# A change to a kernel

A Trainium2 kernel in Tile. Each change is traced through the code before it is run; then its result is given, and at the end why.

## The reference

~~~python
import numpy as np
import jax
import jax.numpy as jnp
def _softmax(x, axis=-1):
    return jax.nn.softmax(x, axis=axis)
def _gelu(x):
    return jax.nn.gelu(x, approximate=True)
def _silu(x):
    return jax.nn.silu(x)
def _sigmoid(x):
    return jax.nn.sigmoid(x)
def _layernorm(x, axis=-1, eps=1e-05):
    m = jnp.mean(x, axis=axis, keepdims=True)
    v = jnp.var(x, axis=axis, keepdims=True)
    return (x - m) / jnp.sqrt(v + eps)
def _scatter_add(tgt, idx, src, axis=0):
    return tgt.at[idx].add(src)
def _segment_sum(src, seg, n):
    return jax.ops.segment_sum(src, seg, n)
kernel_name = 'mk_xattn_seq_d1_seqx_r2_03d48e'
def setup_inputs(seed: int=0):
    np.random.seed(seed)
    _w = jnp.asarray
    def _rec_inputs():
        import jax
        import jax.numpy as jnp
        _rk = jax.random.key(seed)
        x = 7.22e-05 + 1 * jax.random.normal(jax.random.fold_in(_rk, 1), (4, 1024, 1024), jnp.float32)
        _lenS = 1024 - jax.random.randint(jax.random.fold_in(_rk, 7), (4,), 0, max(1, 1024 // 4) + 1, jnp.int32)
        _lenS2 = 1601 - jax.random.randint(jax.random.fold_in(_rk, 8), (4,), 0, max(1, 1601 // 4) + 1, jnp.int32)
        _ctx_2048P = jax.random.normal(jax.random.fold_in(_rk, 11), (4, 16, 1024), jnp.float32)
        _ctx_2048c = jax.random.dirichlet(jax.random.fold_in(_rk, 511), 0.3 * jnp.ones((16,), jnp.float32), (4, 1601))
        _ctx_2048t = jnp.einsum('bsk,bkd->bsd', _ctx_2048c, _ctx_2048P)
        _ctx_2048t = _ctx_2048t * jax.lax.rsqrt(jnp.mean(jnp.square(_ctx_2048t)) + 1e-12) * 0.953939
        ctx_2048 = 4.13588e-05 + 0.999923 * (_ctx_2048t + 0.3 * jax.random.normal(jax.random.fold_in(_rk, 611), (4, 1601, 1024), jnp.float32))
        _validS = jnp.arange(1024)[None, :] < _lenS[:, None]
        _validS2 = jnp.arange(1601)[None, :] < _lenS2[:, None]
        _causal = jnp.tril(jnp.ones((1024, 1024), dtype=bool))
        mask_Bx1xSxS2_ff0 = jnp.where(jnp.ones((4, 1, 1024, 1601), dtype=bool), 0.0, -1000000000.0).astype(jnp.float32)
        return (x, ctx_2048, mask_Bx1xSxS2_ff0)
    x, ctx_2048, mask_Bx1xSxS2_ff0 = _rec_inputs()
    def _L0_xattn_setup():
        import jax, jax.numpy as jnp
        import numpy as np
        H = 1024
        NH = 32
        KVH = 8
        HD = H // NH
        GROUPS = NH // KVH
        EPS = 1e-06
        B, L, S = (4, 512, 512)
        def _gqa_forward(hidden_state, encoder_hidden_state, encoder_attention_mask, Wq, bq, Wk, bk, Wv, bv, Wo, bo, gamma, beta):
            b, l, _ = hidden_state.shape
            s = encoder_hidden_state.shape[1]
            q = hidden_state @ Wq + bq
            k = encoder_hidden_state @ Wk + bk
            v = encoder_hidden_state @ Wv + bv
            q = q.reshape(b, l, KVH, GROUPS, HD).transpose(0, 2, 3, 1, 4)
            k = k.reshape(b, s, KVH, HD).transpose(0, 2, 1, 3)
            v = v.reshape(b, s, KVH, HD).transpose(0, 2, 1, 3)
            scale = 1.0 / jnp.sqrt(jnp.asarray(HD, q.dtype))
            scores = jnp.einsum('bkgld,bksd->bkgls', q, k) * scale
            scores = scores + encoder_attention_mask[:, :, None, :, :]
            attn = jax.nn.softmax(scores, axis=-1)
            out = jnp.einsum('bkgls,bksd->bkgld', attn, v)
            out = out.transpose(0, 3, 1, 2, 4).reshape(b, l, H)
            out = out @ Wo + bo
            x = out + hidden_state
            mu = jnp.mean(x, axis=-1, keepdims=True)
            var = jnp.var(x, axis=-1, keepdims=True)
            return (x - mu) * jax.lax.rsqrt(var + EPS) * gamma + beta
        key = jax.random.key(seed)
        ks = jax.random.split(key, 12)
        sd = 0.02
        return {'hidden_state': jax.random.normal(ks[0], (B, L, H), jnp.float32), 'encoder_hidden_state': jax.random.normal(ks[1], (B, S, H), jnp.float32), 'encoder_attention_mask': jnp.zeros((B, 1, L, S), jnp.float32), 'Wq': jax.random.normal(ks[2], (H, H), jnp.float32) * sd, 'bq': jnp.zeros((H,), jnp.float32), 'Wk': jax.random.normal(ks[3], (H, KVH * HD), jnp.float32) * sd, 'bk': jnp.zeros((KVH * HD,), jnp.float32), 'Wv': jax.random.normal(ks[4], (H, KVH * HD), jnp.float32) * sd, 'bv': jnp.zeros((KVH * HD,), jnp.float32), 'Wo': jax.random.normal(ks[5], (H, H), jnp.float32) * sd, 'bo': jnp.zeros((H,), jnp.float32), 'gamma': jnp.ones((H,), jnp.float32), 'beta': jnp.zeros((H,), jnp.float32)}
    _L0_xattn_all = _L0_xattn_setup()
    _L0_xattn_in = {k: v for k, v in _L0_xattn_all.items() if k in ('Wq', 'bq', 'Wk', 'bk', 'Wv', 'bv', 'Wo', 'bo', 'gamma', 'beta')}
    del _L0_xattn_all
    return {'x': x, 'ctx_2048': ctx_2048, 'mask_Bx1xSxS2_ff0': mask_Bx1xSxS2_ff0, 'L0_xattn_Wq': _L0_xattn_in['Wq'], 'L0_xattn_bq': _L0_xattn_in['bq'], 'L0_xattn_Wk': _L0_xattn_in['Wk'], 'L0_xattn_bk': _L0_xattn_in['bk'], 'L0_xattn_Wv': _L0_xattn_in['Wv'], 'L0_xattn_bv': _L0_xattn_in['bv'], 'L0_xattn_Wo': _L0_xattn_in['Wo'], 'L0_xattn_bo': _L0_xattn_in['bo'], 'L0_xattn_gamma': _L0_xattn_in['gamma'], 'L0_xattn_beta': _L0_xattn_in['beta']}
def reference(x, ctx_2048, mask_Bx1xSxS2_ff0, L0_xattn_Wq, L0_xattn_bq, L0_xattn_Wk, L0_xattn_bk, L0_xattn_Wv, L0_xattn_bv, L0_xattn_Wo, L0_xattn_bo, L0_xattn_gamma, L0_xattn_beta):
    import jax
    import jax.numpy as jnp
    def _L0_xattn_ref(hidden_state, encoder_hidden_state, encoder_attention_mask, Wq, bq, Wk, bk, Wv, bv, Wo, bo, gamma, beta):
        import jax, jax.numpy as jnp
        import numpy as np
        H = 1024
        NH = 32
        KVH = 8
        HD = H // NH
        GROUPS = NH // KVH
        EPS = 1e-06
        B, L, S = (4, 512, 512)
        def _gqa_forward(hidden_state, encoder_hidden_state, encoder_attention_mask, Wq, bq, Wk, bk, Wv, bv, Wo, bo, gamma, beta):
            b, l, _ = hidden_state.shape
            s = encoder_hidden_state.shape[1]
            q = hidden_state @ Wq + bq
            k = encoder_hidden_state @ Wk + bk
            v = encoder_hidden_state @ Wv + bv
            q = q.reshape(b, l, KVH, GROUPS, HD).transpose(0, 2, 3, 1, 4)
            k = k.reshape(b, s, KVH, HD).transpose(0, 2, 1, 3)
            v = v.reshape(b, s, KVH, HD).transpose(0, 2, 1, 3)
            scale = 1.0 / jnp.sqrt(jnp.asarray(HD, q.dtype))
            scores = jnp.einsum('bkgld,bksd->bkgls', q, k) * scale
            scores = scores + encoder_attention_mask[:, :, None, :, :]
            attn = jax.nn.softmax(scores, axis=-1)
            out = jnp.einsum('bkgls,bksd->bkgld', attn, v)
            out = out.transpose(0, 3, 1, 2, 4).reshape(b, l, H)
            out = out @ Wo + bo
            x = out + hidden_state
            mu = jnp.mean(x, axis=-1, keepdims=True)
            var = jnp.var(x, axis=-1, keepdims=True)
            return (x - mu) * jax.lax.rsqrt(var + EPS) * gamma + beta
        return _gqa_forward(hidden_state, encoder_hidden_state, encoder_attention_mask, Wq, bq, Wk, bk, Wv, bv, Wo, bo, gamma, beta)
    x = _L0_xattn_ref(x, ctx_2048, mask_Bx1xSxS2_ff0, L0_xattn_Wq, L0_xattn_bq, L0_xattn_Wk, L0_xattn_bk, L0_xattn_Wv, L0_xattn_bv, L0_xattn_Wo, L0_xattn_bo, L0_xattn_gamma, L0_xattn_beta)
    return x
_drawn_inputs = setup_inputs
def setup_inputs(seed=0):
    import zlib
    import numpy as np
    out = dict(_drawn_inputs(seed))
    spreads = {'L0_xattn_bq': (0.0, 0.8),
     'L0_xattn_bk': (0.0, 2.0),
     'L0_xattn_bv': (0.0, 0.1),
     'L0_xattn_bo': (0.0, 0.1),
     'L0_xattn_gamma': (1.0, 0.2),
     'L0_xattn_beta': (0.0, 0.1)}
    factors = {}
    for name, (base, spread) in spreads.items():
        noise = np.random.default_rng([zlib.crc32(name.encode()), seed]).standard_normal(out[name].shape)
        drawn = base * np.exp(spread * noise) if base else spread * noise
        out[name] = jnp.asarray(drawn.astype(out[name].dtype))
    for name, factor in factors.items():
        out[name] = (out[name] * factor).astype(out[name].dtype)
    return out
~~~

## The kernel

This version passes the check below.

~~~python
import heapq
from contextlib import ExitStack
import concourse.bass as bass
import concourse.tile as tile
from concourse import mybir
from concourse.masks import make_identity
from concourse._compat import with_exitstack
FP = mybir.dt.float32
I32 = mybir.dt.int32
HP = mybir.dt.float16
AF = mybir.ActivationFunctionType
ALU = mybir.AluOpType
AX = mybir.AxisListType
PSUM = bass.MemoryType.PSUM
DRAM = bass.MemoryType.DRAM
P = 128
HD = 32
G = 4
EXP_SHIFT = 10.0
X_SCALE = 16.0
W_SCALE = 256.0
V_SCALE = 64.0
Q_SCALE = 0.5
EPS = 1e-6
RSQRT_SEED = 0x5F3759DF
PAIRS = ((0, 0), (1, 0), (0, 1))
CFG = dict(LAG=5, C=4, HI=(1100, 1100), LO=(1450, 1450), NZ=4, NHL=4, NT=3, NPT=5, TL=2, ZL=2, PB=(1, 3), GAP=2, PER=(1.3, 1.3, 1.3, 1.3), CAP=1.5, BA=0.2, FEED=0.9, QA=4, OB=6, NR=3, PH=1, PL=2)
@with_exitstack
def kernel_body(ctx: ExitStack, tc: tile.TileContext, x, xT, cT, mask,
                      Wq, bq, Wk, bk, Wv, bv, Wo, bo, gamma, beta, out):
    nc = tc.nc
    B, L, D = x.shape
    S = mask.shape[2]
    KVD = Wk.shape[1]
    KV = KVD // HD
    H = KV * G
    KC = D // P
    NC = -(-S // P)
    LT = L // P
    KB = KVD // P
    LASTK = S - (NC - 1) * P
    SA = 1024
    SB = S - SA
    LH = 512 if L % 512 == 0 else L
    K_SCALE = 1.0 / (Q_SCALE * HD ** 0.5)
    UNS = 1.0 / (X_SCALE * W_SCALE)
    NQ = D // 256
    pool = lambda name, bufs, **kw: ctx.enter_context(tc.tile_pool(name=name, bufs=bufs, **kw))
    const = pool("const", 1)
    dram = pool("dram", 1, space=DRAM)
    sb = pool("sb", 2)
    sm = pool("sm", 8)
    ps_s = pool("ps_s", 2, space=PSUM)
    ps_o = pool("ps_o", CFG["PB"][0], space=PSUM)
    ps_t = pool("ps_t", CFG["PB"][1], space=PSUM)
    qd = [[dram.tile([2, 2, P, L], HP, name=f"qd_{b}_{k}") for k in range(KV // 2)] for b in range(B)]
    kd = [[dram.tile([2, P, S], HP, name=f"kd_{b}_{k}") for k in range(KB)] for b in range(B)]
    vd = [dram.tile([P, NC, KV, 2 * HD], HP, name=f"vd_{b}") for b in range(B)]
    ad = [[dram.tile([P, 2, KC, P], HP, name=f"ad_{b}_{t}") for t in range(LT)] for b in range(B)]
    wqd = [dram.tile([P, 2, KC, 256], HP, name=f"wqd_{i}") for i in range(NQ)]
    wkd = dram.tile([P, 2, 2, KC, KVD], HP, name="wkd")
    ident = const.tile([P, P], FP, name="ident")
    make_identity(nc, ident)
    bq_s = const.tile([P, KV], FP, name="bq_s")
    nc.sync.dma_start(out=bq_s, in_=bq.rearrange("(k p) -> p k", p=P))
    nc.vector.tensor_scalar_mul(bq_s, bq_s, Q_SCALE)
    bk_s = const.tile([P, KB], FP, name="bk_s")
    nc.sync.dma_start(out=bk_s, in_=bk.rearrange("(k p) -> p k", p=P))
    nc.vector.tensor_scalar_mul(bk_s, bk_s, K_SCALE)
    def bcast(src, n, name):
        t = const.tile([P, n], FP, name=name)
        nc.sync.dma_start(out=t, in_=src.rearrange("(o n) -> o n", o=1).to_broadcast([P, n]))
        return t
    bv_s = bcast(bv, KVD, "bv_s")
    nc.vector.tensor_scalar_mul(bv_s, bv_s, V_SCALE)
    bgA = const.tile([P, KC * 1024], HP, name="bgA")
    bgB = const.tile([P, KC * 1024], HP, name="bgB")
    C = CFG["C"]
    DC = NC - C
    C0 = C * P
    hls = [const.tile([P, 2, DC * P], HP, name=f"hl{i}") for i in range(CFG["NHL"])]
    for t in hls:
        nc.gpsimd.memset(t[:, :, S - C0:], 0.0)
    bo_hl = const.tile([2, D], HP, name="bo_hl")
    ones = const.tile([2, P], HP, name="ones")
    nc.gpsimd.memset(ones, W_SCALE)
    def load_bo():
        f = sb.tile([P, S], FP, tag="z", name="raw", bufs=CFG["NZ"])[:1, :D]
        nc.sync.dma_start(out=f, in_=bo.rearrange("(o n) -> o n", o=1))
        t = sb.tile([P, 2 * DC, P], HP, tag="T", name="T", bufs=CFG["NT"])[:1, :KC].rearrange("p c n -> p (c n)")
        nc.vector.tensor_scalar(bo_hl[:1], f, V_SCALE, None, ALU.mult)
        nc.vector.scalar_tensor_tensor(t, f, V_SCALE, bo_hl[:1], ALU.mult, ALU.subtract)
        nc.sync.dma_start(out=bo_hl[1:2], in_=t)
    start = [True]
    mode = [0]
    END = "end"
    now = [0]
    seq = [0]
    queues = {"act": [], "pool": [], "dve": [], "sp": []}
    def later(q, d, fn):
        if start[0]:
            fn()
        else:
            heapq.heappush(queues[q], (now[0] + d, seq[0], fn))
            seq[0] += 1
    def flush(q):
        while queues[q] and queues[q][0][0] <= now[0]:
            heapq.heappop(queues[q])[2]()
    def drain():
        while any(queues.values()):
            q = min((q for q in queues.values() if q), key=lambda q: q[0][:2])
            heapq.heappop(q)[2]()
    def split(hi, lo, raw, scale, d0, d1, open_):
        def high():
            if start[0]:
                nc.scalar.activation(hi, raw, AF.Copy, scale=scale)
            else:
                nc.gpsimd.tensor_scalar(hi, raw, scale, 1.0, ALU.mult, ALU.mult)
        def low():
            if scale == 1.0:
                nc.vector.tensor_tensor(lo, raw, hi, ALU.subtract)
            else:
                nc.vector.scalar_tensor_tensor(lo, raw, scale, hi, ALU.mult, ALU.subtract)
            open_[0] -= 1
        later("pool", d0, high)
        later("dve", d1, low)
    def pieces(src, n0, n, hl, scale):
        k = 1
        while k < KC and 2 * k * n <= (1024 if start[0] else 512):
            k *= 2
        cs = range(0, KC, k)
        open_ = [len(cs)]
        return [(src, c, k, n0, n, hl, scale, open_) for c in cs]
    def wait(open_):
        while open_[0] > 0:
            yield END
    def feed(src, c, k, n0, n, hl, scale, open_):
        if start[0]:
            t = sb.tile([P, S], FP, tag="z", name="raw", bufs=CFG["NZ"])
        else:
            t = sb.tile([P, 512], FP, tag="raw", name="raw", bufs=CFG["NR"])
        t = t[:, :k * n].rearrange("p (c n) -> p c n", c=k)
        nc.sync.dma_start(out=t, in_=src[c * P:(c + k) * P, n0:n0 + n].rearrange("(c p) n -> p c n", p=P))
        split(hl[:, 0, c:c + k, :n], hl[:, 1, c:c + k, :n], t, scale, CFG["PH"], CFG["PL"], open_)
    def feed_all(ps):
        for p in ps:
            later("sp", 0, lambda p=p: feed(*p))
            yield CFG["FEED"]
        yield from wait(ps[0][-1])
    def bg_ps():
        return ps_t.tile([P, 512], FP, tag="t", name="ps")
    def fetch(pairs):
        open_ = [len(pairs)]
        def fn(dst, src):
            nc.sync.dma_start(out=dst, in_=src)
            open_[0] -= 1
        for d, (dst, src) in enumerate(pairs):
            later("sp", d, lambda dst=dst, src=src: fn(dst, src))
        return open_
    def mm3(ps, lhs, rhs, side=(), first=True):
        n = ps.shape[1]
        side = list(side)
        every = KC // len(side) if side else KC + 1
        for c in range(KC):
            if c % every == 0 and side:
                p = side.pop(0)
                later("sp", 0, lambda p=p: feed(*p))
            for i, (u, v) in enumerate(PAIRS):
                nc.tensor.matmul(ps, lhsT=lhs(u, c), rhs=rhs(v, c),
                                 start=first and c == 0 and i == 0, stop=c == KC - 1 and i == 2)
                if c < KC - 1 or i < 2:
                    yield n / 2400
    def hilo(ps, n, bias, scale, store):
        def evac():
            t = sb.tile([P, 512], FP, tag="pt", name="pt")
            nc.scalar.activation(t[:, :n], ps[:, :n], AF.Identity, bias=bias, scale=scale)
            rest(t)
        def rest(t):
            hl = []
            def high():
                hl.append(sb.tile([P, 2, 512], HP, tag="phl", name="phl"))
                if start[0]:
                    nc.scalar.copy(hl[0][:, 0, :n], t[:, :n])
                else:
                    nc.gpsimd.tensor_scalar(hl[0][:, 0, :n], t[:, :n], 1.0, 1.0, ALU.mult, ALU.mult)
            def low():
                nc.vector.tensor_tensor(hl[0][:, 1, :n], t[:, :n], hl[0][:, 0, :n], ALU.subtract)
            later("pool", 1, high)
            later("dve", 2, low)
            later("sp", 3, lambda: store(hl[0]))
        later("act", 0, evac)
    cs = bgA.rearrange("p (s t c n) -> p s t c n", s=2, t=2, c=KC)
    xs = bgA.rearrange("p (t c n) -> p t c n", t=2, c=KC)
    wq_sl = bgB.rearrange("p (s t c n) -> p s t c n", s=2, t=2, c=KC)
    wkv = bgB.rearrange("p (w t c n) -> p w t c n", w=2, t=2, c=KC)
    wo_h = [t.rearrange("p (t c n) -> p t c n", t=2, c=KC) for t in (bgA, bgB)]
    def v_out(ps, m, b, sc):
        def evac():
            v = sb.tile([P, 512], FP, tag="pt", name="pt")[:m, :KVD]
            nc.vector.scalar_tensor_tensor(v, ps[:m, :KVD], UNS * V_SCALE, bv_s[:m], ALU.mult, ALU.add)
            v3 = v.rearrange("p (k d) -> p k d", d=HD)
            hl = []
            def high():
                hl.append(sb.tile([P, KV, 2, HD], HP, tag="phl", name="vhl"))
                if start[0]:
                    nc.scalar.copy(hl[0][:m, :, 0], v3)
                else:
                    nc.gpsimd.tensor_scalar(hl[0][:m, :, 0], v3, 1.0, 1.0, ALU.mult, ALU.mult)
            def low():
                nc.vector.tensor_tensor(hl[0][:m, :, 1], v3, hl[0][:m, :, 0], ALU.subtract)
            later("pool", 1, high)
            later("dve", 2, low)
            later("sp", 3, lambda: nc.sync.dma_start(
                out=vd[b][:m, sc], in_=hl[0][:m].rearrange("p k t d -> p k (t d)")))
        later("dve", 0, evac)
    def bg_kv(b, first=False):
        mode[0] = 0
        if first:
            for wi, w in enumerate((Wk, Wv)):
                yield from feed_all(pieces(w, 0, KVD, wkv[:, wi], W_SCALE))
            nc.sync.dma_start(out=wkd, in_=wkv)
        else:
            got = fetch([(wkv[:, w], wkd[:, w]) for w in range(2)])
        chunks = [(ci, s0, min(256, S - s0)) for ci, s0 in enumerate(range(0, S, 256))]
        todo = [pieces(cT[b], s0, n, cs[:, ci % 2], X_SCALE) for ci, s0, n in chunks]
        yield from feed_all(todo[0])
        if not first:
            yield from wait(got)
        for ci, s0, n in chunks:
            hl = cs[:, ci % 2]
            yield from wait(todo[ci][0][-1])
            nxt = todo[ci + 1] if ci + 1 < len(chunks) else []
            for kb in range(KB):
                ps = bg_ps()
                ksl = slice(kb * P, (kb + 1) * P)
                side = nxt[kb * 2:kb * 2 + 2]
                yield from mm3(ps[:, :n], lambda u, c: wkv[:, 0, u, c, ksl], lambda v, c: hl[:, v, c, :n], side)
                def store(o, kb=kb, s0=s0, n=n):
                    for u in range(2):
                        nc.sync.dma_start(out=kd[b][kb][u, :, s0:s0 + n], in_=o[:, u, :n])
                hilo(ps, n, bk_s[:, kb:kb + 1], UNS * K_SCALE, store)
                yield END
            for s1 in range(0, n, P):
                m = min(P, n - s1)
                ps = bg_ps()
                yield from mm3(ps[:m, :KVD], lambda u, c: hl[:, u, c, s1:s1 + m], lambda v, c: wkv[:, 1, v, c])
                v_out(ps, m, b, (s0 + s1) // P)
                yield END
    def bg_q(b, l0, n, first=False):
        wis = range(NQ)
        def get_w(wi):
            w = wq_sl[:, wi % 2]
            return fetch([(w[:, :, c:c + 2], wqd[wi][:, :, c:c + 2]) for c in range(0, KC, 2)])
        def wpieces(wi):
            return pieces(Wq, wi * 256, 256, wq_sl[:, wi % 2], W_SCALE)
        def keep(wi):
            later("sp", 1, lambda: nc.sync.dma_start(out=wqd[wi], in_=wq_sl[:, wi % 2]))
        if first:
            yield from feed_all(wpieces(wis[0]))
            keep(wis[0])
            got = [0]
        else:
            got = get_w(wis[0])
        yield from feed_all(pieces(xT[b], l0, n, xs, X_SCALE))
        for wi in wis:
            w = wq_sl[:, wi % 2]
            yield from wait(got)
            if first and wi != wis[0]:
                keep(wi)
            nxt = []
            if wi != wis[-1]:
                if first:
                    nxt = wpieces(wi + 1)
                    got = nxt[0][-1]
                else:
                    got = get_w(wi + 1)
            for j in range(2):
                k = wi * 2 + j
                ps = bg_ps()
                yield from mm3(ps[:, :n], lambda u, c: w[:, u, c, j * P:(j + 1) * P],
                               lambda v, c: xs[:, v, c, :n], nxt[j * 2:j * 2 + 2])
                def store(o, k=k):
                    for u in range(2):
                        nc.sync.dma_start(out=qd[b][k // 2][u, k % 2, :, l0:l0 + n], in_=o[:, u, :n])
                hilo(ps, n, bq_s[:, k:k + 1], UNS * Q_SCALE, store)
                yield END
    def o_load(b, lt):
        at = sb.tile([P, 2, KC, P], HP, tag="atl", name="atl", bufs=2)
        nc.sync.dma_start(out=at, in_=ad[b][lt])
        return at
    def y_load(b, lt):
        y = sb.tile([P, D], FP, tag="y", name="y", bufs=2)
        nc.sync.dma_start(out=y, in_=x[b, lt * P:(lt + 1) * P, :])
        return y
    def bg_os(todo):
        todo = list(todo)
        got = {}
        def load(t):
            def fn():
                got[t] = o_load(*t)
            later("sp", 0, fn)
        asked = set()
        for i, t in enumerate(todo):
            if t not in asked:
                while t not in stored:
                    yield END
                load(t)
                asked.add(t)
                for _ in range(3):
                    yield END
            while t not in got:
                yield END
            mode[0] = 1
            while i > 1 and todo[i - 2] not in finished:
                yield END
            later("sp", 0, lambda t=t: got.__setitem__((t, "y"), y_load(*t)))
            while (t, "y") not in got:
                yield END
            at, y = got[t], got[t, "y"]
            st = sm.tile([P, 2, 6], FP, tag="bn", name="bn", bufs=2)
            for n in range(2):
                sl = slice(n * 512, (n + 1) * 512)
                if n == 1 and i + 1 < len(todo) and todo[i + 1] in stored:
                    load(todo[i + 1])
                    asked.add(todo[i + 1])
                ps = bg_ps()
                nc.tensor.matmul(ps, lhsT=ones, rhs=bo_hl[:, sl], start=True, stop=False)
                yield .22
                yield from mm3(ps, lambda u, c: at[:, u, c], lambda v, c: wo_h[n][:, v, c], (), False)
                def evac(ps=ps, sl=sl, y=y):
                    nc.vector.scalar_tensor_tensor(y[:, sl], ps, 1.0 / (W_SCALE * V_SCALE), y[:, sl],
                                                   ALU.mult, ALU.add)
                later("dve", 0, evac)
                later("dve", 1, lambda n=n, sl=sl, st=st, y=y: nc.vector.bn_stats(st[:, n], y[:, sl]))
                if n == 1:
                    norm(*t, y, st)
                yield END
    def norm(b, lt, y, st):
        mv = sm.tile([P, 8], FP, tag="mv", name="mv", bufs=2)
        mean, var, v, h, r, t = (mv[:, i:i + 1] for i in range(6))
        ops = [lambda: nc.vector.bn_aggr(mv[:, 0:2], st)]
        def scaled():
            nc.vector.tensor_scalar(v, var, EPS, None, ALU.add)
            nc.vector.tensor_scalar(h, var, EPS, -0.5, ALU.add, ALU.mult)
        ops.append(scaled)
        ops.append(lambda r=r, t=t: nc.vector.tensor_scalar(t.bitcast(I32), v.bitcast(I32), 1, None,
                                                   ALU.logical_shift_right))
        ops.append(lambda r=r, t=t: nc.vector.tensor_scalar(r.bitcast(I32), t.bitcast(I32), -1, RSQRT_SEED,
                                                   ALU.mult, ALU.add))
        for _ in range(3):
            ops.append(lambda r=r, t=t: nc.vector.tensor_scalar(t, r, r, h, ALU.mult, ALU.mult))
            ops.append(lambda r=r, t=t: nc.vector.tensor_scalar(t, t, 1.5, r, ALU.add, ALU.mult))
            r, t = t, r
        for n in range(2):
            sl = slice(n * 512, (n + 1) * 512)
            ops.append(lambda sl=sl: nc.vector.scalar_tensor_tensor(
                y[:, sl], y[:, sl], mean, ga_s[:, sl], ALU.subtract, ALU.mult))
            ops.append(lambda sl=sl, r=r: nc.vector.scalar_tensor_tensor(
                y[:, sl], y[:, sl], r, be_s[:, sl], ALU.mult, ALU.add))
        d = 2
        for i, op in enumerate(ops):
            later("dve", d, op)
            d += i % 2 if i < len(ops) - 5 else 1
        def store():
            nc.sync.dma_start(out=out[b, lt * P:(lt + 1) * P, :], in_=y)
            finished.add((b, lt))
        later("sp", d, store)
    tiles = [(b, lt, h) for b in range(B) for lt in range(LT) for h in range(H)]
    kst, vst, vft, mst, qst, ost, ast, grp, acc, sums = ({} for _ in range(10))
    W = {}
    stored, finished = set(), set()
    at_done = []
    def loads(i):
        b, lt, h = tiles[i]
        k, g = divmod(h, G)
        if lt == 0 and g == 0:
            kst[b, k] = sb.tile([3 * HD, S], HP, tag="k", name="k", bufs=8)
            kb, r = k // (P // HD), k % (P // HD) * HD
            for j, u in enumerate((0, 0, 1)):
                nc.sync.dma_start(out=kst[b, k][j * HD:(j + 1) * HD], in_=kd[b][kb][u, r:r + HD])
            if k % 2 == 0:
                t = vst[b, k // 2] = sb.tile([P, NC, 2, 2 * HD], HP, tag="v", name="v", bufs=4)
                nc.sync.dma_start(out=t[:, :NC - 1], in_=vd[b][:, :NC - 1, k:k + 2])
                nc.sync.dma_start(out=t[:LASTK, NC - 1], in_=vd[b][:LASTK, NC - 1, k:k + 2])
                f = vft[b, k // 2] = sb.tile([P, C, 2, HD], FP, tag="vf", name="vf", bufs=4)
                later("pool", 3, lambda: nc.gpsimd.tensor_tensor(
                    f, t[:, :C, :, :HD], t[:, :C, :, HD:], ALU.add))
        if h == 0:
            mst[b, lt] = sb.tile([P, S], FP, tag="m", name="m")
            nc.sync.dma_start(out=mst[b, lt], in_=mask[b, lt * P:(lt + 1) * P, :])
    def load_q(i):
        b, lt, h = tiles[i]
        k = h // G
        t = qst[b, lt, k // 2] = sb.tile([3 * HD, 2 * G, P], HP, tag="q", name="q", bufs=2)
        for j, u in enumerate((0, 1, 0)):
            src = qd[b][k // 2][u].rearrange("k (g d) l -> d (k g) l", d=HD)
            nc.sync.dma_start(out=t[j * HD:(j + 1) * HD], in_=src[:, :, lt * P:(lt + 1) * P])
    def scores(i, s0, s1):
        b, lt, h = tiles[i]
        k, g = divmod(h, G)
        q, ks = qst[b, lt, k // 2][:, k % 2 * G + g], kst[b, k]
        ps = ps_s.tile([P, SA], FP, tag="s", name="ps")
        for n0 in range(s0, s1, 512):
            n = min(512, s1 - n0)
            nc.tensor.matmul(ps[:, n0 - s0:n0 - s0 + n], lhsT=q, rhs=ks[:, n0:n0 + n], start=True, stop=True)
        W[i, s0] = ps
    def ttr(i):
        b, lt, h = tiles[i]
        k, g = divmod(h, G)
        m = mst[b, lt]
        if g == 0:
            grp[b, lt, k] = sm.tile([P, 3, G], FP, tag="st", name="st", bufs=4)
        st = grp[b, lt, k]
        z = W[i, "z"] = sb.tile([P, S], FP, tag="z", name="z", bufs=CFG["NZ"])
        mx = sm.tile([P, 2], FP, tag="mx", name="mx", bufs=4)
        nc.vector.tensor_tensor_reduce(out=z[:, :SA], in0=W.pop((i, 0)), in1=m[:, :SA], scale=1.0, scalar=-3e38,
                                       op0=ALU.add, op1=ALU.max, accum_out=mx[:, 0:1])
        nc.vector.tensor_tensor_reduce(out=z[:, SA:S], in0=W.pop((i, SA))[:, :SB], in1=m[:, SA:S], scale=1.0,
                                       scalar=mx[:, 0:1], op0=ALU.add, op1=ALU.max,
                                       accum_out=mx[:, 1:2])
        nc.vector.tensor_scalar(st[:, 0, g:g + 1], mx[:, 1:2], -1.0, EXP_SHIFT, ALU.mult, ALU.add)
    def exp_hi(i):
        b, lt, h = tiles[i]
        k, g = divmod(h, G)
        st, z, hl = grp[b, lt, k], W[i, "z"], hls[i % CFG["NHL"]]
        nc.scalar.activation(z, z, AF.Exp, bias=st[:, 0, g:g + 1], accum_out=st[:, 1, g:g + 1])
        e = W[i, "hi"] = CFG["HI"][mode[0]]
        W[i, "lo"] = CFG["LO"][mode[0]]
        nc.scalar.copy(hl[:, 0, :e - C0], z[:, C0:e])
    def pool_hi(i):
        e, z, hl = W[i, "hi"], W[i, "z"], hls[i % CFG["NHL"]]
        if e < S:
            nc.gpsimd.tensor_scalar(hl[:, 0, e - C0:S - C0], z[:, e:], 1.0, 1.0, ALU.mult, ALU.mult)
    def pool_lo(i):
        e, z, hl = W[i, "lo"], W[i, "z"], hls[i % CFG["NHL"]]
        nc.gpsimd.tensor_tensor(hl[:, 1, :e - C0], z[:, C0:e], hl[:, 0, :e - C0], ALU.subtract)
    def dve_lo(i):
        e, z, hl = W[i, "lo"], W[i, "z"], hls[i % CFG["NHL"]]
        if e < S:
            nc.vector.tensor_tensor(hl[:, 1, e - C0:S - C0], z[:, e:], hl[:, 0, e - C0:S - C0], ALU.subtract)
    def turn_hl(i):
        T = W[i, "T"] = sb.tile([P, 2 * DC, P], HP, tag="T", name="T", bufs=CFG["NT"])
        nc.sync.dma_start_transpose(T, hls[i % CFG["NHL"]].rearrange("p t s -> p (t s)"))
    def turn_z(i):
        z = W[i, "z"]
        tps = W[i, "tps"] = ps_t.tile([P, C, P], FP, tag="t", name="tps")
        for c in range(C):
            nc.tensor.transpose(tps[:, c], z[:, c * P:(c + 1) * P], ident)
    def keep_pt(i):
        pt = W[i, "pt"] = sb.tile([P, C, P], FP, tag="ptp", name="ptp", bufs=CFG["NPT"])
        nc.scalar.copy(pt, W.pop((i, "tps")))
    def av32(i):
        b, lt, h = tiles[i]
        k = h // G
        f = vft[b, k // 2]
        am = ps_t.tile([P, P], FP, tag="t", name="am")
        pts = [W.pop((i - G + 1 + j, "pt")) for j in range(G)]
        for c in range(C):
            for j in range(G):
                nc.tensor.matmul(am[j * HD:(j + 1) * HD], lhsT=f[:, c, k % 2], rhs=pts[j][:, c],
                                 start=c == 0, stop=c == C - 1)
        def fn():
            ams = sums[b, lt, k] = sm.tile([P, P], FP, tag="am", name="ams", bufs=2)
            nc.scalar.copy(ams, am)
        later("act", 0, fn)
    def av16(i):
        b, lt, h = tiles[i]
        k, g = divmod(h, G)
        T = W.pop((i, "T"))
        v = vst[b, k // 2][:, :, k % 2]
        if g == 0:
            acc[b, lt, k] = ps_o.tile([P, G, 3, HD], FP, tag="acc", name="acc")
        a = acc[b, lt, k]
        for p, n in ((0, 2), (1, 1)):
            for c in range(C, NC):
                kk = P if c < NC - 1 else LASTK
                nc.tensor.matmul(a[:, g, :n], lhsT=T[:kk, p * DC + c - C], rhs=v[:kk, c, :n * HD],
                                 start=p == 0 and c == C, stop=p == 1 and c == NC - 1)
        for key in ("z", "hi", "lo"):
            W.pop((i, key))
        if g < G - 1:
            return
        nc.tensor.matmul(a[:, :, 2], lhsT=sums.pop((b, lt, k)), rhs=ident.rearrange("p (g d) -> p g d", d=HD),
                         start=True, stop=True)
        st = grp.pop((b, lt, k))
        if k % 2 == 0:
            ost[b, lt] = sb.tile([P, 2, G, HD], FP, tag="o", name="o")
        o = ost[b, lt]
        t = sm.tile([P, G, HD], FP, tag="t", name="t", bufs=1)
        def fold():
            nc.vector.reciprocal(st[:, 2], st[:, 1])
            nc.vector.tensor_reduce(t, a.rearrange("p g t d -> p g d t"), AX.X, ALU.add)
        later("dve", 0, fold)
        later("pool", 0, lambda: nc.gpsimd.tensor_tensor(
            o[:, k % 2], t, st[:, 2].unsqueeze(2).to_broadcast([P, G, HD]), ALU.mult))
        if k % 2:
            at_done.append((i + 2, b, lt, k, o))
    def turn_o(b, lt, k, o):
        if k == 1:
            ast[b, lt] = sb.tile([P, 2, KC, P], HP, tag="at", name="at", bufs=1)
        at = ast[b, lt]
        tps = ps_t.tile([P, 2, P], FP, tag="t", name="tps")
        for j in range(2):
            nc.tensor.transpose(tps[:, j], o[:, j].rearrange("p g d -> p (g d)"), ident)
        ks = slice(k - 1, k + 1)
        later("act", 0, lambda: nc.scalar.copy(at[:, 0, ks], tps))
        later("dve", 1, lambda: nc.vector.tensor_tensor(at[:, 1, ks], tps, at[:, 0, ks], ALU.subtract))
        if k == KV - 1:
            def store():
                nc.sync.dma_start(out=ad[b][lt], in_=at)
                stored.add((b, lt))
            later("sp", 1, store)
    blocks = [(l0, LH) for l0 in range(0, L, LH)]
    def run(g):
        for _ in g:
            pass
    run(bg_q(0, 0, P, True))
    run(bg_kv(0, True))
    load_bo()
    ga_s = bcast(gamma, D, "ga_s")
    be_s = bcast(beta, D, "be_s")
    start[0] = False
    def background():
        for l0, n in [(P, LH - P)] + blocks[1:]:
            if n:
                yield from bg_q(0, l0, n)
            yield ("q", l0 + n)
        todo = [(b, lt) for b in range(B - 1) for lt in range(LT)]
        for b in range(1, B):
            if b == 2:
                ready, todo = todo[:CFG["OB"]], todo[CFG["OB"]:]
                yield from bg_wo()
                yield from bg_os(ready)
            yield from bg_kv(b)
            for l0, n in blocks:
                yield from bg_q(b, l0, n)
            yield ("b", b - 1)
        yield from bg_wo()
        yield from bg_os(todo + [(B - 1, lt) for lt in range(LT)])
        yield ("all",)
    def bg_wo():
        for i in range(2):
            yield from feed_all(pieces(Wo, i * 512, 512, wo_h[i], W_SCALE))
    bg = background()
    seen = {("q", P)}
    credit = [0.0]
    hold = [0]
    def spend(limit, slot):
        used = 0.0
        if 2 * now[0] + slot < hold[0]:
            return
        while credit[0] > 0 and used < limit:
            u = next(bg, END)
            if u is END:
                hold[0] = 2 * now[0] + slot + CFG["GAP"]
                break
            if isinstance(u, tuple):
                seen.add(u)
                continue
            credit[0] -= u
            used += u
    def until(tag):
        while tag not in seen:
            u = next(bg)
            if isinstance(u, tuple):
                seen.add(u)
            drain()
        drain()
    prev = {}
    instructions = nc.cur_bb.bb.instructions
    mark = [len(instructions)]
    def chain():
        for ins in instructions[mark[0]:]:
            if ins.engine in prev:
                tc.add_manual_dep(ins, prev[ins.engine], mybir.DependencyInfo(
                    mybir.DependencyClass.NoSync, mybir.DependencyReason.DATA), reason="order")
            prev[ins.engine] = ins.name
        mark[0] = len(instructions)
    n = len(tiles)
    LAG, AHEAD, TL, ZL = CFG["LAG"], 8, CFG["TL"], CFG["ZL"]
    have = lambda i: 0 <= i < n
    i = -AHEAD
    while i < n + LAG + 6 or ("all",) not in seen or any(queues.values()):
        now[0] = i
        j = i + AHEAD
        if have(i):
            credit[0] = min(credit[0] + CFG["PER"][tiles[i][0]], CFG["CAP"])
        elif i >= n:
            credit[0] = 100.0
        if have(i):
            scores(i, 0, SA)
        if i >= 0:
            spend(CFG["BA"], 0)
        if have(i):
            scores(i, SA, S)
        if have(i - ZL):
            turn_z(i - ZL)
        if have(i - LAG):
            av16(i - LAG)
        if have(i - ZL - 1) and tiles[i - ZL - 1][2] % G == G - 1:
            av32(i - ZL - 1)
            credit[0] -= 1.2
        if at_done and at_done[0][0] <= i - LAG:
            turn_o(*at_done.pop(0)[1:])
        if i >= 0:
            spend(100.0, 1)
        if have(i):
            ttr(i)
        if have(i - 1):
            dve_lo(i - 1)
        flush("dve")
        if have(i - ZL):
            keep_pt(i - ZL)
        flush("act")
        if have(i):
            exp_hi(i)
            pool_hi(i)
        flush("pool")
        if have(i):
            pool_lo(i)
        if have(i - TL):
            turn_hl(i - TL)
        flush("sp")
        if have(j):
            b, lt, h = tiles[j]
            if h == 0 and lt == 0 and b > 0:
                until(("b", b - 1))
            loads(j)
        j = i + CFG["QA"]
        if have(j) and tiles[j][2] % 8 == 0:
            b, lt, h = tiles[j]
            if b == 0 and h == 0 and lt:
                until(("q", LH * (1 + lt * P // LH)))
            load_q(j)
        chain()
        i += 1
_NAMES = ["Wq", "bq", "Wk", "bk", "Wv", "bv", "Wo", "bo", "gamma", "beta"]
def build(nc, arrays):
    args = [nc.dram_tensor(n, a.shape, mybir.dt.from_np(a.dtype), kind="ExternalInput").ap()
            for n, a in arrays.items()]
    args.append(nc.dram_tensor("y", arrays["x"].shape, FP, kind="ExternalOutput").ap())
    with tile.TileContext(nc, schedule_with_timeline_sim=True) as tc:
        kernel_body(tc, *args)
def layout(inputs):
    import numpy as np
    x = np.ascontiguousarray(inputs["x"])
    c = np.asarray(inputs["ctx_2048"])
    mask = np.ascontiguousarray(inputs["mask_Bx1xSxS2_ff0"])
    arrays = {
        "x": x,
        "xT": np.ascontiguousarray(x.transpose(0, 2, 1)),
        "cT": np.ascontiguousarray(c.transpose(0, 2, 1)),
        "mask": mask.reshape(mask.shape[0], mask.shape[2], mask.shape[3]),
    }
    for n in _NAMES:
        arrays[n] = np.ascontiguousarray(inputs["L0_xattn_" + n])
    return arrays
def kernel(**inputs):
    import concourse.bacc as bacc
    from concourse.bass_utils import run_bass_kernel_spmd
    arrays = layout(inputs)
    nc = bacc.Bacc("TRN2", target_bir_lowering=False, num_devices=1)
    build(nc, arrays)
    r = run_bass_kernel_spmd(nc, [arrays], core_ids=[0])
    return r.results[0]["y"]
~~~

## The check

Each version is built for the chip and then run in the instruction-level simulator with its race detector on. The run must end, and the outputs must be finite and agree with the reference within bounds. A version can fail by a data race, a semaphore race, a deadlock, NaN or inf, wrong values, a read of memory that it has not written, or a refusal by the build. The simulator fills memory that was never written with NaN and refuses most reads of bytes that still belong to an earlier tile. Tile gives a tile its slot at its first write; tiles of one tag take their slots in the order in which the code first writes them, while other ready work may be reordered; a deadlock over slots is found when the kernel is built. The race detector takes semaphore waits and drains, with what follows from them, as order. Queue order serves between TensorE's matmuls and transposes, except in the row-tile case below; on another engine it does not order a compute instruction's write after an earlier compute instruction's read, whatever the distance. It also counts as data races, when nothing orders them, two engines on one PSUM bank and 32-partition quadrant, reads included; two matmuls from different row tiles of one tiling mode into one bank and quadrant; and two Pool instructions in which different Q7 cores both read or both write the same 16 partitions, the cores being counted from each operand's start partition. A wait on an engine's compute instruction covers its earlier compute instructions. Most reads of SBUF or PSUM bytes last written under another tensor's name are refused, padding included.

## Change 1, to the kernel above

~~~diff
--- before.py
+++ after.py
@@ -24,7 +24,7 @@
 EPS = 1e-6
 RSQRT_SEED = 0x5F3759DF
 PAIRS = ((0, 0), (1, 0), (0, 1))
-CFG = dict(LAG=5, C=4, HI=(1100, 1100), LO=(1450, 1450), NZ=4, NHL=4, NT=3, NPT=5, TL=2, ZL=2, PB=(1, 3), GAP=2, PER=(1.3, 1.3, 1.3, 1.3), CAP=1.5, BA=0.2, FEED=0.9, QA=4, OB=6, NR=3, PH=1, PL=2)
+CFG = dict(LAG=6, C=4, HI=(1100, 1100), LO=(1500, 1500), NZ=4, NHL=3, NT=4, NPT=5, TL=2, ZL=2, DL=2, PB=(1, 3), GAP=1, PER=(1.3, 1.3, 1.3, 1.3), CAP=1.5, BA=0.2, FEED=0.9, QA=4, OB=6, NR=3, PH=1, PL=2, SD=3)
 @with_exitstack
 def kernel_body(ctx: ExitStack, tc: tile.TileContext, x, xT, cT, mask,
                       Wq, bq, Wk, bk, Wv, bv, Wo, bo, gamma, beta, out):
@@ -53,8 +53,8 @@
     ps_s = pool("ps_s", 2, space=PSUM)
     ps_o = pool("ps_o", CFG["PB"][0], space=PSUM)
     ps_t = pool("ps_t", CFG["PB"][1], space=PSUM)
-    qd = [[dram.tile([2, 2, P, L], HP, name=f"qd_{b}_{k}") for k in range(KV // 2)] for b in range(B)]
-    kd = [[dram.tile([2, P, S], HP, name=f"kd_{b}_{k}") for k in range(KB)] for b in range(B)]
+    qd = [[dram.tile([3, 2, P, L], HP, name=f"qd_{b}_{k}") for k in range(KV // 2)] for b in range(B)]
+    kd = [dram.tile([3, KB, P, S], HP, name=f"kd_{b}") for b in range(B)]
     vd = [dram.tile([P, NC, KV, 2 * HD], HP, name=f"vd_{b}") for b in range(B)]
     ad = [[dram.tile([P, 2, KC, P], HP, name=f"ad_{b}_{t}") for t in range(LT)] for b in range(B)]
     wqd = [dram.tile([P, 2, KC, 256], HP, name=f"wqd_{i}") for i in range(NQ)]
@@ -95,6 +95,7 @@
     mode = [0]
     END = "end"
     now = [0]
+    pend = [0]
     seq = [0]
     queues = {"act": [], "pool": [], "dve": [], "sp": []}
     def later(q, d, fn):
@@ -170,49 +171,62 @@
                                  start=first and c == 0 and i == 0, stop=c == KC - 1 and i == 2)
                 if c < KC - 1 or i < 2:
                     yield n / 2400
-    def hilo(ps, n, bias, scale, store):
+    def stores(fn):
+        def go():
+            fn()
+            pend[0] -= 1
+        later("sp", CFG["SD"], go)
+    def hilo(ps, n, bias, scale, out, save=None):
+        pend[0] += 1
         def evac():
             t = sb.tile([P, 512], FP, tag="pt", name="pt")
             nc.scalar.activation(t[:, :n], ps[:, :n], AF.Identity, bias=bias, scale=scale)
             rest(t)
         def rest(t):
-            hl = []
+            o = []
             def high():
-                hl.append(sb.tile([P, 2, 512], HP, tag="phl", name="phl"))
+                o.append(out())
                 if start[0]:
-                    nc.scalar.copy(hl[0][:, 0, :n], t[:, :n])
+                    nc.scalar.copy(o[0][:, 0], t[:, :n])
                 else:
-                    nc.gpsimd.tensor_scalar(hl[0][:, 0, :n], t[:, :n], 1.0, 1.0, ALU.mult, ALU.mult)
+                    nc.gpsimd.tensor_scalar(o[0][:, 0], t[:, :n], 1.0, 1.0, ALU.mult, ALU.mult)
             def low():
-                nc.vector.tensor_tensor(hl[0][:, 1, :n], t[:, :n], hl[0][:, 0, :n], ALU.subtract)
+                nc.vector.tensor_tensor(o[0][:, 1], t[:, :n], o[0][:, 0], ALU.subtract)
             later("pool", 1, high)
             later("dve", 2, low)
-            later("sp", 3, lambda: store(hl[0]))
+            stores(lambda: save and save())
         later("act", 0, evac)
     cs = bgA.rearrange("p (s t c n) -> p s t c n", s=2, t=2, c=KC)
     xs = bgA.rearrange("p (t c n) -> p t c n", t=2, c=KC)
     wq_sl = bgB.rearrange("p (s t c n) -> p s t c n", s=2, t=2, c=KC)
     wkv = bgB.rearrange("p (w t c n) -> p w t c n", w=2, t=2, c=KC)
     wo_h = [t.rearrange("p (t c n) -> p t c n", t=2, c=KC) for t in (bgA, bgB)]
-    def v_out(ps, m, b, sc):
+    def v_out(ps, m, out, save):
+        pend[0] += 1
         def evac():
             v = sb.tile([P, 512], FP, tag="pt", name="pt")[:m, :KVD]
             nc.vector.scalar_tensor_tensor(v, ps[:m, :KVD], UNS * V_SCALE, bv_s[:m], ALU.mult, ALU.add)
             v3 = v.rearrange("p (k d) -> p k d", d=HD)
-            hl = []
+            o = []
             def high():
-                hl.append(sb.tile([P, KV, 2, HD], HP, tag="phl", name="vhl"))
+                o.append(out()[:m])
                 if start[0]:
-                    nc.scalar.copy(hl[0][:m, :, 0], v3)
+                    nc.scalar.copy(o[0][:, :, 0], v3)
                 else:
-                    nc.gpsimd.tensor_scalar(hl[0][:m, :, 0], v3, 1.0, 1.0, ALU.mult, ALU.mult)
+                    nc.gpsimd.tensor_scalar(o[0][:, :, 0], v3, 1.0, 1.0, ALU.mult, ALU.mult)
             def low():
-                nc.vector.tensor_tensor(hl[0][:m, :, 1], v3, hl[0][:m, :, 0], ALU.subtract)
+                nc.vector.tensor_tensor(o[0][:, :, 1], v3, o[0][:, :, 0], ALU.subtract)
             later("pool", 1, high)
             later("dve", 2, low)
-            later("sp", 3, lambda: nc.sync.dma_start(
-                out=vd[b][:m, sc], in_=hl[0][:m].rearrange("p k t d -> p k (t d)")))
+            stores(lambda: save and save())
         later("dve", 0, evac)
+    def shared(shape):
+        box = []
+        def get():
+            if not box:
+                box.append(sb.tile(shape, HP, tag="phl", name="phl"))
+            return box[0]
+        return get
     def bg_kv(b, first=False):
         mode[0] = 0
         if first:
@@ -230,27 +244,36 @@
             hl = cs[:, ci % 2]
             yield from wait(todo[ci][0][-1])
             nxt = todo[ci + 1] if ci + 1 < len(chunks) else []
+            get = shared([P, 2, KB, 256])
+            def k_save(get=get, s0=s0, n=n):
+                o = get()
+                nc.sync.dma_start(out=kd[b][1:3, :, :, s0:s0 + n].rearrange("u k p n -> p (u k) n"),
+                                  in_=o.rearrange("p u k n -> p (u k) n")[:, :, :n])
+                nc.sync.dma_start(out=kd[b][0, :, :, s0:s0 + n].rearrange("k p n -> p k n"), in_=o[:, 0, :, :n])
             for kb in range(KB):
                 ps = bg_ps()
                 ksl = slice(kb * P, (kb + 1) * P)
                 side = nxt[kb * 2:kb * 2 + 2]
                 yield from mm3(ps[:, :n], lambda u, c: wkv[:, 0, u, c, ksl], lambda v, c: hl[:, v, c, :n], side)
-                def store(o, kb=kb, s0=s0, n=n):
-                    for u in range(2):
-                        nc.sync.dma_start(out=kd[b][kb][u, :, s0:s0 + n], in_=o[:, u, :n])
-                hilo(ps, n, bk_s[:, kb:kb + 1], UNS * K_SCALE, store)
+                hilo(ps, n, bk_s[:, kb:kb + 1], UNS * K_SCALE,
+                     lambda kb=kb, get=get, n=n: get()[:, :, kb, :n], k_save if kb == KB - 1 else None)
                 yield END
-            for s1 in range(0, n, P):
-                m = min(P, n - s1)
+            get = shared([P, 2, KV, 2, HD])
+            k = -(-n // P)
+            def v_save(get=get, k=k, m=n - (k - 1) * P, sc=s0 // P):
+                o = get().rearrange("p s k t d -> p s (k t d)")
+                nc.sync.dma_start(out=vd[b][:m, sc:sc + k].rearrange("p s k d -> p s (k d)"), in_=o[:m, :k])
+            for i in range(k):
+                m = min(P, n - i * P)
                 ps = bg_ps()
-                yield from mm3(ps[:m, :KVD], lambda u, c: hl[:, u, c, s1:s1 + m], lambda v, c: wkv[:, 1, v, c])
-                v_out(ps, m, b, (s0 + s1) // P)
+                yield from mm3(ps[:m, :KVD], lambda u, c: hl[:, u, c, i * P:i * P + m], lambda v, c: wkv[:, 1, v, c])
+                v_out(ps, m, lambda i=i, get=get: get()[:, i], v_save if i == k - 1 else None)
                 yield END
     def bg_q(b, l0, n, first=False):
         wis = range(NQ)
         def get_w(wi):
             w = wq_sl[:, wi % 2]
-            return fetch([(w[:, :, c:c + 2], wqd[wi][:, :, c:c + 2]) for c in range(0, KC, 2)])
+            return fetch([(w[:, :, c:c + KC // 2], wqd[wi][:, :, c:c + KC // 2]) for c in range(0, KC, KC // 2)])
         def wpieces(wi):
             return pieces(Wq, wi * 256, 256, wq_sl[:, wi % 2], W_SCALE)
         def keep(wi):
@@ -279,10 +302,12 @@
                 ps = bg_ps()
                 yield from mm3(ps[:, :n], lambda u, c: w[:, u, c, j * P:(j + 1) * P],
                                lambda v, c: xs[:, v, c, :n], nxt[j * 2:j * 2 + 2])
-                def store(o, k=k):
-                    for u in range(2):
-                        nc.sync.dma_start(out=qd[b][k // 2][u, k % 2, :, l0:l0 + n], in_=o[:, u, :n])
-                hilo(ps, n, bq_s[:, k:k + 1], UNS * Q_SCALE, store)
+                get = shared([P, 2, 512])
+                def q_save(get=get, wi=wi, j=j):
+                    d, o = qd[b][wi][:, j, :, l0:l0 + n], get()
+                    nc.sync.dma_start(out=d[0:2].rearrange("u p n -> p u n"), in_=o[:, :, :n])
+                    nc.sync.dma_start(out=d[2], in_=o[:, 0, :n])
+                hilo(ps, n, bq_s[:, k:k + 1], UNS * Q_SCALE, lambda get=get: get()[:, :, :n], q_save)
                 yield END
     def o_load(b, lt):
         at = sb.tile([P, 2, KC, P], HP, tag="atl", name="atl", bufs=2)
@@ -375,9 +400,7 @@
         k, g = divmod(h, G)
         if lt == 0 and g == 0:
             kst[b, k] = sb.tile([3 * HD, S], HP, tag="k", name="k", bufs=8)
-            kb, r = k // (P // HD), k % (P // HD) * HD
-            for j, u in enumerate((0, 0, 1)):
-                nc.sync.dma_start(out=kst[b, k][j * HD:(j + 1) * HD], in_=kd[b][kb][u, r:r + HD])
+            nc.sync.dma_start(out=kst[b, k], in_=kd[b].rearrange("u h (d k) s -> (u h d) k s", k=KV)[:, k])
             if k % 2 == 0:
                 t = vst[b, k // 2] = sb.tile([P, NC, 2, 2 * HD], HP, tag="v", name="v", bufs=4)
                 nc.sync.dma_start(out=t[:, :NC - 1], in_=vd[b][:, :NC - 1, k:k + 2])
@@ -392,9 +415,8 @@
         b, lt, h = tiles[i]
         k = h // G
         t = qst[b, lt, k // 2] = sb.tile([3 * HD, 2 * G, P], HP, tag="q", name="q", bufs=2)
-        for j, u in enumerate((0, 1, 0)):
-            src = qd[b][k // 2][u].rearrange("k (g d) l -> d (k g) l", d=HD)
-            nc.sync.dma_start(out=t[j * HD:(j + 1) * HD], in_=src[:, :, lt * P:(lt + 1) * P])
+        src = qd[b][k // 2].rearrange("u j (d g) l -> (u j d) g l", g=2 * G)
+        nc.sync.dma_start(out=t, in_=src[:, :, lt * P:(lt + 1) * P])
     def scores(i, s0, s1):
         b, lt, h = tiles[i]
         k, g = divmod(h, G)
@@ -410,11 +432,15 @@
         m = mst[b, lt]
         if g == 0:
             grp[b, lt, k] = sm.tile([P, 3, G], FP, tag="st", name="st", bufs=4)
-        st = grp[b, lt, k]
         z = W[i, "z"] = sb.tile([P, S], FP, tag="z", name="z", bufs=CFG["NZ"])
         mx = sm.tile([P, 2], FP, tag="mx", name="mx", bufs=4)
         nc.vector.tensor_tensor_reduce(out=z[:, :SA], in0=W.pop((i, 0)), in1=m[:, :SA], scale=1.0, scalar=-3e38,
                                        op0=ALU.add, op1=ALU.max, accum_out=mx[:, 0:1])
+        W[i, "mx"] = mx
+    def ttr2(i):
+        b, lt, h = tiles[i]
+        k, g = divmod(h, G)
+        m, st, z, mx = mst[b, lt], grp[b, lt, k], W[i, "z"], W.pop((i, "mx"))
         nc.vector.tensor_tensor_reduce(out=z[:, SA:S], in0=W.pop((i, SA))[:, :SB], in1=m[:, SA:S], scale=1.0,
                                        scalar=mx[:, 0:1], op0=ALU.add, op1=ALU.max,
                                        accum_out=mx[:, 1:2])
@@ -524,6 +550,7 @@
         for l0, n in [(P, LH - P)] + blocks[1:]:
             if n:
                 yield from bg_q(0, l0, n)
+            yield from wait(pend)
             yield ("q", l0 + n)
         todo = [(b, lt) for b in range(B - 1) for lt in range(LT)]
         for b in range(1, B):
@@ -534,6 +561,7 @@
             yield from bg_kv(b)
             for l0, n in blocks:
                 yield from bg_q(b, l0, n)
+            yield from wait(pend)
             yield ("b", b - 1)
         yield from bg_wo()
         yield from bg_os(todo + [(B - 1, lt) for lt in range(LT)])
@@ -565,7 +593,6 @@
             if isinstance(u, tuple):
                 seen.add(u)
             drain()
-        drain()
     prev = {}
     instructions = nc.cur_bb.bb.instructions
     mark = [len(instructions)]
@@ -577,7 +604,7 @@
             prev[ins.engine] = ins.name
         mark[0] = len(instructions)
     n = len(tiles)
-    LAG, AHEAD, TL, ZL = CFG["LAG"], 8, CFG["TL"], CFG["ZL"]
+    LAG, AHEAD, TL, ZL, DL = CFG["LAG"], 8, CFG["TL"], CFG["ZL"], CFG["DL"]
     have = lambda i: 0 <= i < n
     i = -AHEAD
     while i < n + LAG + 6 or ("all",) not in seen or any(queues.values()):
@@ -606,8 +633,10 @@
             spend(100.0, 1)
         if have(i):
             ttr(i)
-        if have(i - 1):
-            dve_lo(i - 1)
+        if have(i - DL):
+            dve_lo(i - DL)
+        if have(i):
+            ttr2(i)
         flush("dve")
         if have(i - ZL):
             keep_pt(i - ZL)
@@ -653,7 +682,11 @@
         "mask": mask.reshape(mask.shape[0], mask.shape[2], mask.shape[3]),
     }
     for n in _NAMES:
-        arrays[n] = np.ascontiguousarray(inputs["L0_xattn_" + n])
+        a = np.asarray(inputs["L0_xattn_" + n])
+        w = {"q": 2 * G * HD, "k": a.shape[-1]}.get(n[-1])
+        if w:
+            a = a.reshape(-1, a.shape[-1] // w, w // HD, HD).swapaxes(-1, -2).reshape(a.shape)
+        arrays[n] = np.ascontiguousarray(a)
     return arrays
 def kernel(**inputs):
     import concourse.bacc as bacc
~~~

### Trace

**Step 1, hunks in order.**
- CFG: LAG 5→6, LO 1450→1500, NHL 4→3, NT 3→4, GAP 2→1; new DL=2, SD=3.
- DRAM: `qd` gains a third plane; `kd` becomes one `[3, KB, P, S]` tile per batch.
- `pend`, `stores`, `hilo`, `v_out`, `shared`: several pieces share one `phl` tile; stores are counted.
- `bg_kv`, `bg_q`: merged saves; `get_w` uses two DMAs instead of four.
- `loads`, `load_q`: one DMA each, in a new row order.
- `ttr` is split into `ttr` and `ttr2`, with `dve_lo(i - DL)` between.
- `background` waits on `pend`; the last `drain()` of `until` goes.
- `layout` permutes Wq, bq, Wk, bk.

**Step 2, K permutation.** KVD=256, KV=8, KB=2. Host: `reshape(-1, 1, 8, 32).swapaxes`, so column = d*8+k. Block kb holds d from 16*kb, at partition (d%16)*8+k. The load `"u h (d k) s -> (u h d) k s"` has strides 8S for d, 128S for h and 256S for u. These merge exactly, into 3*2*16=96 rows, row u*32+d. `k_save` puts hi and lo in planes 1:3 and hi in plane 0: hi, hi, lo, as the removed `(0, 0, 1)`. `bk` gets the same permutation.

**Step 3, Q permutation.** w=256: column = wi*256+d*8+g', with g' the head within eight. `qd[b][wi][:, j]` holds d//16=j, and the load gives row u*32+d, dimension g'. `scores` takes `k % 2 * G + g`, which is g'. Planes are hi, lo, hi, against K's hi, hi, lo: the three products wanted. The last letters of Wv, Wo, gamma and beta match neither key. Values agree.

**Step 4, V saves and the short chunk.** S=1601 gives six chunks of 256 and one of 65. For n=256, k=2 and m=128; `o[:m, :2]` is wholly written. For n=65, k=1 and m=65; only `o[:65, :1]` is read, and LASTK=1601-1536=65. `k_save` reads `[:, :, :n]`, which both kb pieces write. Are half-filled tiles read? No: `k_save` and `v_save` come with the last piece, at sp +3, after its low at +2.

**Step 5, hl and T slots.** At iteration i, `exp_hi(i)` writes `hls[i % 3]`, last read by `turn_hl(i-3)` at i-1. Tile 10 writes hls[1], and tile 7 was turned in iteration 9. `dve_lo(i-2)` precedes `turn_hl(i-2)`. T(i) is written at i+2; its slot was T(i-4)'s, read by `av16` at (i-4)+6=i+2, emitted earlier in that iteration. SBUF is unchanged: one T slot and one hl are each 2*9*128*2=4608 bytes. All `phl` shapes are 1024 fp16.

**Step 6, z, st, sums, acc.** z(i) needs z(i-4), last read at i-2. `st` is made in `ttr`, written in `ttr2`, and last read near base+9; its slot returns at base+16. `sums` is set at i+3 and popped at i+6. acc is folded at base+9 and rewritten at base+10. The new split leaves `mx` in W until `ttr2` pops it.

**Step 7, visibility of stores.** Could a load precede its store in program order, now that `drain()` is gone? `pend` rises in `hilo` and `v_out` and falls after `fn()`. `yield from wait(pend)` holds back ("q", ..) and ("b", ..) until all stores are emitted. Within `until`, each `next(bg)` is followed by `drain()`, so the wait ends. The seed ("q", P) was stored in the start phase. That ordering holds.

**Step 8, GAP=1 and the `pt` tag.** `pt` has two slots; each lives from its evacuation at t through high (Pool, t+1) and low (DVE, t+2). With GAP=2, two ENDs are at least two half-slots apart, one per iteration, so at most two evacuations fall in two iterations. With GAP=1 can there be three?

Ordinary pieces cost 23*256/2400=2.45, so no. At the 65-column chunk each K piece costs 23*65/2400=0.62. Suppose the previous V piece ends in slot 0 of u, the first K piece in slot 1 of u, and the second in slot 1 of u+1. The third evacuation, on ACT at u+1, then needs the V piece's low, behind its high on Pool at u+1. That high follows `pool_hi(u+1)`, which needs `exp_hi(u+1)`, emitted on ACT after `flush("act")`. With `chain()` fixing each engine's order, that is a cycle.

**Step 9, does the schedule reach it?** Slot 0 spends only about BA=0.2 (two quanta, 0.213), about a fifth of the work. `credit[0] -= 1.2` at i%4==2 must also miss both u and u+1, leaving two phases of four. If V ends in slot 1 of u, the first K piece takes 0.2 in slot 0 and ends in slot 1 of u+1; the second ends at u+2, whose DVE flush has already emitted the low. So about one alignment in ten, met for b=1, 2, 3. The exact credit at these points follows from a long run of iterations not carried out here, so the cycle is possible, not shown.

**Step 10, `phl` and `ps_t`.** With V's last evacuation at u, its save is at u+3; the next V tile's first write is about u+4, after two K pieces. Q pieces are some four iterations apart, past SD=3. In `ps_t`, `av32` falls at i%4==2; `turn_o` now at i%8==7, so they no longer meet. `keep_pt` frees `turn_z`'s bank in its own iteration, so three slots likely suffice.

**Step 11, engines.** New Pool operands are SBUF, start at partition 0 and keep their cores. DMAs touch SBUF and DRAM only. The PSUM page bars Pool and DMA from PSUM (the Trainium skill, "PSUM — Partial Sum Buffer"); none of the new accesses go there.

**Step 12, weighing.** Values, slots and space close. The riskiest new access is the permuted K load, closed by `swapaxes(-1, -2)` matching `"(d k)"`. The remaining danger is the `pt` cycle at the 65-column chunk, which needs a particular credit alignment. The forecast is a pass, with deadlock the main alternative.

Verdict before the run: it passes the check (chance of passing: 69 in 100).

### Result

The version passed the check.

## Why change 1 passed

A near version gave wrong values:

~~~text
output 0 (4, 1024, 1024): relative error 6.839e-02 (under 2e-2 is asked for); farthest at (2, 139, 71): 0.6524586081504822 for 0.08724737167358398
~~~

From that version to this one:

~~~diff
--- before.py
+++ after.py
@@ -248,7 +248,7 @@
             def k_save(get=get, s0=s0, n=n):
                 o = get()
-                nc.sync.dma_start(out=kd[b][0:2, :, :, s0:s0 + n].rearrange("u k p n -> p (u k) n"),
+                nc.sync.dma_start(out=kd[b][1:3, :, :, s0:s0 + n].rearrange("u k p n -> p (u k) n"),
                                   in_=o.rearrange("p u k n -> p (u k) n")[:, :, :n])
-                nc.sync.dma_start(out=kd[b][2, :, :, s0:s0 + n].rearrange("k p n -> p k n"), in_=o[:, 0, :, :n])
+                nc.sync.dma_start(out=kd[b][0, :, :, s0:s0 + n].rearrange("k p n -> p k n"), in_=o[:, 0, :, :n])
             for kb in range(KB):
                 ps = bg_ps()
~~~

The easiest place to break is the pairing of the three planes in the 96-row contraction of `scores`. `q_save` writes `qd` as high, low, high: `d[0:2]` takes `o`'s two halves and `d[2]` takes `o[:, 0, :n]`. With K arriving as high, high, low, the sum is high·high + low·high + high·low. `k_save` does this with `kd[b][1:3, ...]` for high and low and `kd[b][0, ...]` for the second high. `loads` stacks the planes in that order through `"u h (d k) s -> (u h d) k s"`, as the removed `(0, 0, 1)` did.

The near version wrote `0:2` and plane `2`, so K came as high, low, high. Each score was then 2·high·high + low·low: almost double, and without the cross terms. Every byte was written, the shapes were legal and the softmax stayed finite, so the only message was `relative error 6.839e-02`. Only these plane indices differ between the two versions, which pins the cause.

The deciding rule comes from the code: row r of Q multiplies row r of K. The host permutation only moves columns of Wq, bq, Wk and bk, and it leaves d in the same order within each plane on both sides, so it cannot repair a plane mismatch.

On a chip. No chip run of this version is shown, and a pass in the simulator leaves that open.

The trace in hindsight. The forecast was right. Steps 2 and 3 decided it: "hi, hi, lo" for K against "hi, lo, hi" for Q gives "the three products wanted", which is the property the near version lacked. Step 12 named the permutation in the same K load as the riskiest point rather than the plane order, although both were closed.

The pass settles the open doubt of steps 8 and 9 for this build: the `pt` cycle at the 65-column chunk was not met under this configuration. Other credit settings are not run. The estimate of one alignment in ten in step 9 rested on credit values that were not traced. No step rested on left-out lines.

To carry over. When separate high and low loads are merged into one DMA over stacked planes, write out the plane order of both matmul operands row block by row block, and check that the products are high·high and the two cross terms.
